# A change to a kernel

A Trainium2 kernel in raw Bass. Each change is traced through the code before it is run; then its result is given, and at the end why.

## The inputs

From the reference program:

~~~python
kernel_name = 'mk_perceiver_d2_seqx_r4_52f1ef'
~~~

The reference program's inputs, by name, type and shape:

~~~text
x: float32 [8, 64, 256]
ctx_1024: float32 [8, 1024, 256]
mask_BxSxS2_bk0: bool [8, 64, 1024]
L0_xattn_Wq: float32 [256, 256]
L0_xattn_Wkv: float32 [512, 256]
L0_xattn_Wo: float32 [256, 256]
L0_xattn_nbias: float32 [1]
L0_attn_W_B: float32 [256, 256]
L0_attn_b_B: float32 [256]
L0_attn_W_C: float32 [256, 256]
L0_attn_b_C: float32 [256]
L0_attn_W_dt1: float32 [256, 64]
L0_attn_b_dt1: float32 [64]
L0_attn_W_dt2: float32 [64, 256]
L0_attn_b_dt2: float32 [256]
L0_attn_omega_base: float32 [256]
L0_attn_D: float32 [256]
L0_attn_W_out: float32 [256, 256]
L0_attn_b_out: float32 [256]
L0_ffn_q_w: float32 [256, 256]
L0_ffn_q_b: float32 [256]
L0_ffn_k_w: float32 [256, 128]
L0_ffn_k_b: float32 [128]
L0_ffn_v_w: float32 [256, 128]
L0_ffn_v_b: float32 [128]
L0_ffn_o_w: float32 [256, 256]
L0_ffn_o_b: float32 [256]
L0_ffn_router_w: float32 [256, 8]
L0_ffn_router_b: float32 [8]
L0_ffn_w1: float32 [8, 256, 512]
L0_ffn_b1: float32 [8, 512]
L0_ffn_w2: float32 [8, 512, 256]
L0_ffn_b2: float32 [8, 256]
L1_xattn_w_q: float32 [256, 1024]
L1_xattn_w_k: float32 [256, 1024]
L1_xattn_w_v: float32 [256, 1024]
L1_xattn_w_o: float32 [1024, 256]
L1_attn_Wq: float32 [256, 512]
L1_attn_bq: float32 [512]
L1_attn_Wk: float32 [256, 512]
L1_attn_bk: float32 [512]
L1_attn_Wv: float32 [256, 512]
L1_attn_bv: float32 [512]
L1_attn_Wo: float32 [512, 256]
L1_attn_bo: float32 [256]
L1_attn_alpha: float32 [8, 64]
L1_attn_aug_param: float32 [1, 8, 64]
L1_attn_ln_scale: float32 [256]
L1_attn_ln_bias: float32 [256]
L1_ffn_Wg: float32 [256, 8]
L1_ffn_bg: float32 [8]
L1_ffn_W1: float32 [8, 256, 1024]
L1_ffn_b1: float32 [8, 1024]
L1_ffn_W2: float32 [8, 1024, 256]
L1_ffn_b2: float32 [8, 256]
~~~

## The kernel

This version passes the check below. Parts that the changes do not touch are left out, as marked.

~~~python
import concourse.bass as bass
from concourse import mybir
from contextlib import ExitStack
F32 = mybir.dt.float32
F32R = mybir.dt.float32r
BF16 = mybir.dt.bfloat16
U8 = mybir.dt.uint8
ALU = mybir.AluOpType
ACT = mybir.ActivationFunctionType
AX = mybir.AxisListType.X
P = 128
B, T, D = 8, 64, 256
NT = B * T
TT = NT // P
DC = D // P
S = 1024
KT = S // P
E = 8
LN_EPS = 1e-5
MAGIC = 12582912.0
def bc(ap, axis, n):
    v = ap.unsqueeze(axis)
    shape = list(v.shape)
    shape[axis] = n
    return v.broadcast_to(shape)
# ... lines 26 to 35 left out
    def step(ins, wait=True):
        count[0] += 1
        ins.then_inc(sem, 1)
        if wait:
            engine.wait_ge(sem, count[0])
# ... lines 41 to 47 left out
        self.ident = self.sb("ident", [P, P])
# ... lines 49 to 56 left out
    def sb(self, name, shape, dt=F32, ctx=None):
        return (ctx or self.ctx).enter_context(self.nc.sbuf_tensor(name, shape, dt))
    def sem(self, name):
        s = self.nc.alloc_semaphore(name=name)
        self.sems.append(s)
        return s
# ... lines 63 to 71 left out
    def bank(self, i):
        return self.ps[i // 2][:, 512 * (i % 2):512 * (i % 2) + 512]
# ... lines 74 to 131 left out
        last = nc.tensor.matmul(out, a[i], b[j], start=start and n == 0, stop=stop and n == 2,
                                skip_group_check=skip)
    return last
def xattn0(core, x_d, ctxT_d, maskT_d, wqT_d, wkvT_d, woT_d, nbias_d):
    nc = core.nc
    H, HD = 16, 16
    HC = P // HD
    RT, HR = 4, 2
    NU, NP = 4, 4
# ... lines 141 to 143 left out
    with ExitStack() as ctx:
        sb = lambda name, shape, dt=F32: core.sb("a_" + name, shape, dt, ctx)
        sem = lambda name: core.sem("a_" + name)
# ... lines 147 to 169 left out
        x_in, wkv_in, w_in, const = sem("x_in"), sem("wkv_in"), sem("w_in"), sem("const")
# ... lines 171 to 180 left out
        o_ready, y_psum, x_out = sem("o_ready"), sem("y_psum"), sem("x_out")
        norm = Norm(core, "a")
        ident, x = core.ident, core.x
# ... lines 184 to 209 left out
        def _(pool):
# ... lines 211 to 216 left out
            step(g.affine_select(out=headmask[:], in_=headmask[:], compare_op=ALU.is_ge, fill=0.0,
                                 base=0, pattern=[[-HD, HC]], channel_multiplier=1))
            step(g.affine_select(out=headmask[:], in_=headmask[:], compare_op=ALU.is_ge, fill=0.0,
                                 base=HD - 1, pattern=[[HD, HC]], channel_multiplier=-1))
# ... lines 221 to 229 left out
        def _(act):
            A = nc.scalar
# ... lines 232 to 370 left out
        def _(pe):
            t = nc.tensor
            w2 = (wkv_hi, wkv_lo)
# ... lines 374 to 393 left out
            def scores(n):
# ... lines 395 to 400 left out
                for c in range(DC):
                    first = 256 * (n % 2) + P * c
                    for r in range(RT):
                        rows = slice(32 * r, 32 * r + 32)
# ... lines 405 to 488 left out
def memory0(core, a):
# ... lines 490 to 494 left out
    with ExitStack() as ctx:
        sb = lambda name, shape, dt=F32: core.sb("b_" + name, shape, dt, ctx)
        sem = lambda name: core.sem("b_" + name)
# ... lines 498 to 512 left out
        base = sb("base", [P, TT, D])
        w_in, const, pool_step, dve_step = sem("w_in"), sem("const"), sem("pool_step"), sem("dve_step")
# ... lines 515 to 519 left out
        ret_ready, y_psum, base_ready, x_out = sem("ret_ready"), sem("y_psum"), sem("base_ready"), sem("x_out")
# ... lines 521 to 550 left out
        def _(act):
# ... lines 552 to 561 left out
            for i in range(len(factors)):
                if i >= NSQ:
                    act.wait_ge(square_used, i - NSQ + 1)
                nc.scalar.activation(flat(square[i % NSQ]), flat(ez), ACT.Square,
                                     bias=shift[:, i:i + 1]).then_inc(square_ready, 1)
# ... lines 567 to 658 left out
class Gate:
    def __init__(self, core, ctx, tag, top, scale):
        self.c, self.top, self.scale, self.tag = core, top, scale, tag
        sb = lambda name, shape: core.sb(tag + name, shape, F32, ctx)
# ... lines 663 to 667 left out
        self.rank = sb("_gate_rank", [P, TT, E])
        self.wT = sb("_gate_wT", [E, NT])
        sem = lambda name: core.sem(tag + "_gate_" + name)
        self.inn, self.const = sem("in"), sem("const")
# ... lines 672 to 682 left out
        V = self.c.nc.vector
# ... lines 684 to 703 left out
        last = V.scalar_tensor_tensor(w[:], self.rank[:], float(self.top), p[:], ALU.is_lt, ALU.mult)
# ... lines 705 to 713 left out
    def scalar(self, act):
        A = self.c.nc.scalar
# ... lines 716 to 725 left out
class Experts:
    LAG, RH, RG = 2, 4, 4
    def __init__(self, core, ctx, tag, gate, hidden, func, in_ready, in_count):
        self.c, self.tag, self.gate, self.func = core, tag, gate, func
        self.F, self.NF = hidden, hidden // P
        self.in_ready, self.in_count = in_ready, in_count
        sb = lambda name, shape, dt=F32: core.sb(tag + name, shape, dt, ctx)
        NF, HF = self.NF, self.NF // 2
        self.HF = HF
        self.w1 = [sb(f"_w1_{i}", [P, DC, HF * P]) for i in range(2)]
        self.w2 = [sb(f"_w2_{i}", [P, HF, D]) for i in range(2)]
        self.w1p = [[sb(f"_w1_{i}_{n}", [P, DC, HF * P], F32R) for n in ("hi", "lo")] for i in range(2)]
        self.w2p = [[sb(f"_w2_{i}_{n}", [P, HF, D], F32R) for n in ("hi", "lo")] for i in range(2)]
        self.b1, self.b2 = sb("_b1", [P, E, NF]), sb("_b2", [E, D])
        self.inp = [sb(f"_in_{n}", [P, DC, NT], F32R) for n in ("hi", "lo")]
        self.h = sb("_h", [P, self.RH, NT])
        self.hp = [sb(f"_h_{n}", [P, self.RG, NT], F32R) for n in ("hi", "lo")]
        sem = lambda name: core.sem(tag + "_" + name)
        self.b_in = sem("b_in")
# ... lines 745 to 748 left out
        self.h_psum, self.h_ready, self.h_hi, self.h_lo = sem("h_psum"), sem("h_ready"), sem("h_hi"), sem("h_lo")
# ... lines 750 to 754 left out
    def load(self, sp, e, i, w1_d, w2_d):
        rows = self.HF * P
        one = slice(e, e + 1) if isinstance(e, int) else bass.ds(e, 1)
# ... lines 758 to 777 left out
    def low(self, pool, e, i):
        raw, (hi, lo) = self.parts()[i]
        pool.wait_ge(self.hi[i], e + 1)
        self.c.nc.gpsimd.tensor_tensor(lo[:], raw[:], hi[:].bitcast(F32), ALU.subtract).then_inc(self.lo[i], 1)
# ... lines 782 to 794 left out
    def high(self, act, e, i):
        raw, (hi, _) = self.parts()[i]
        NF, HF = self.NF, self.HF
        act.wait_ge(self.inn[i], 16 * e + 16)
        if not isinstance(e, int) or e > 0:
            act.wait_ge(self.h_psum if i < 2 else self.y, NF * e - (NF - HF if i % 2 == 0 else 0))
        self.c.nc.scalar.copy(hi[:], raw[:]).then_inc(self.hi[i], 1)
# ... lines 802 to 804 left out
    def scalar(self, act, inT):
        A, NF = self.c.nc.scalar, self.NF
        def body(e):
            for f in range(NF):
# ... lines 809 to 811 left out
                bias = self.b1[:, e, f:f + 1] if isinstance(e, int) else self.b1[:, bass.ds(e, 1), f]
                A.activation(self.h[:, f % self.RH, :], self.c.bank(f % 4), self.func,
                             bias=bias).then_inc(self.h_ready, 1)
# ... lines 815 to 828 left out
    def vector(self, dve, step, inT):
        V, x = self.c.nc.vector, self.c.x
        def low(e, f):
            dve.wait_ge(self.h_hi, self.NF * e + f + 1)
            V.tensor_tensor(self.hp[1][:, f % self.RG, :], self.h[:, f % self.RH, :],
                            self.hp[0][:, f % self.RG, :].bitcast(F32), ALU.subtract).then_inc(self.h_lo, 1)
# ... lines 835 to 858 left out
    def tensor(self, pe):
        t, NF, HF = self.c.nc.tensor, self.NF, self.HF
        def first(e, f):
# ... lines 862 to 908 left out
        self.rw, self.rb, self.w1, self.b1, self.w2, self.b2 = weights
        self.gate = Gate(core, ctx, tag, top, scale)
        self.experts = Experts(core, ctx, tag, self.gate, hidden, func, in_ready, DC)
# ... lines 912 to 945 left out
def ffn0(core, a):
    nc = core.nc
    H, HD = 16, 8
    HP = H // 2
    with ExitStack() as ctx:
        sem = lambda name: core.sem("c_" + name)
# ... lines 952 to 957 left out
        with ExitStack() as inner:
# ... lines 959 to 970 left out
            w_in, const, pool_step, dve_step = sem("w_in"), sem("const"), sem("pool_step"), sem("dve_step")
# ... lines 972 to 991 left out
            def _(pool):
                step = stepper(pool, pool_step)
                step(nc.gpsimd.memset(headmask[:], 1.0))
                step(nc.gpsimd.affine_select(out=headmask[:], in_=headmask[:], compare_op=ALU.is_ge, fill=0.0,
                                             base=0, pattern=[[-HD, H]], channel_multiplier=1))
                nc.gpsimd.affine_select(out=headmask[:], in_=headmask[:], compare_op=ALU.is_ge, fill=0.0,
                                        base=HD - 1, pattern=[[HD, H]], channel_multiplier=-1
# ... lines 999 to 1009 left out
            def _(act):
# ... lines 1011 to 1031 left out
                for c in range(DC):
                    act.wait_ge(m_psum, c + 1)
                    nc.scalar.activation(mlaT[:, c, :], core.bank(2 + c), ACT.Identity,
                                         bias=bo[:, c:c + 1]).then_inc(mlaT_ready, 1)
# ... lines 1036 to 1128 left out
def xattn1(core, a):
    nc = core.nc
    H, HD = 16, 64
    HP = H // 2
    NG = HP // 2
    x, xn, xnT = core.x, core.xn, core.xnT
    with ExitStack() as ctx:
# ... lines 1136 to 1140 left out
        def one(v, b):
# ... lines 1142 to 1146 left out
        with ExitStack() as inner:
# ... lines 1148 to 1156 left out
            NB = 4
# ... lines 1158 to 1198 left out
            def _(pe):
# ... lines 1200 to 1209 left out
                for u in range(H * DC):
# ... lines 1211 to 1214 left out
                    rows = slice(HD * (h % 2), HD * (h % 2) + HD)
# ... lines 1216 to 1219 left out
        with ExitStack() as inner:
# ... lines 1221 to 1270 left out
            def _(act):
                def context_features(b):
                    act.wait_ge(t_in, 16 * b + 16)
                    wait_if_positive(act, s_psum, HP * b)
                    for c in range(DC):
                        nc.scalar.copy(cT[0][:, c, :], rawT[:, c, :]).then_inc(t_hi, 1)
                def queries(b, half):
                    cols = slice(HALF * P * half, HALF * P * (half + 1))
                    nc.scalar.copy(qb[0][:, :, cols], queries_of(b, half)).then_inc(qb_hi, 1)
                def context_keys(b):
                    act.wait_ge(n_in, 16 * b + 16)
                    wait_if_positive(act, o_psum, HP * b)
                    for i in range(2):
                        ks = slice(KT // 2 * i, KT // 2 * (i + 1))
                        nc.scalar.copy(cN[0][:, ks, :], raw[:, ks, :]).then_inc(n_hi, 1)
# ... lines 1286 to 1290 left out
                def high(b, p):
                    act.wait_ge(pT_psum, HP * b + p + 1)
                    if p % 2 == 0:
                        wait_if_positive(act, o_psum, HP * b + p - 2)
                    g = (p // 2) % 2
                    nc.scalar.copy(pT[0][:, g, :, P * (p % 2):P * (p % 2) + P],
                                   core.ps[2][:].rearrange("p (k n) -> p k n", n=P)).then_inc(pT_hi, 1)
# ... lines 1298 to 1333 left out
            def _(dve):
                def queries(b, half):
                    cols = slice(HALF * P * half, HALF * P * (half + 1))
                    dve.wait_ge(qb_hi, 2 * b + half + 1)
                    nc.vector.tensor_tensor(qb[1][:, :, cols], queries_of(b, half), qb[0][:, :, cols].bitcast(F32),
                                            ALU.subtract).then_inc(qb_lo, 1)
                def low(b, p):
                    dve.wait_ge(pT_hi, HP * b + p + 1)
                    g = (p // 2) % 2
                    cols = slice(P * (p % 2), P * (p % 2) + P)
                    nc.vector.tensor_tensor(pT[1][:, g, :, cols], core.ps[2][:].rearrange("p (k n) -> p k n", n=P),
                                            pT[0][:, g, :, cols].bitcast(F32), ALU.subtract).then_inc(pT_lo, 1)
# ... lines 1346 to 1378 left out
            def _(pe):
# ... lines 1380 to 1398 left out
                def outputs(b, g, c):
                    pe.wait_ge(pT_lo, HP * b + 2 * g + 2)
                    wait_if_positive(pe, o_read, NG * b + g - 1)
# ... lines 1402 to 1427 left out
        with ExitStack() as inner:
# ... lines 1429 to 1431 left out
            v_psum, oT_act, oT_dve, y_psum, x_out = (sem("v_psum"), sem("oT_act"), sem("oT_dve"), sem("y_psum"),
# ... lines 1433 to 1435 left out
            def _(act):
                for p in range(0, HP, 2):
                    act.wait_ge(v_psum, p + 1)
                    nc.scalar.copy(oT[:, p, :], core.bank(p % 4)).then_inc(oT_act, 1)
            @block.vector
            def _(dve):
# ... lines 1442 to 1444 left out
                for j in range(2):
                    dve.wait_ge(y_psum, j + 1)
# ... lines 1447 to 1450 left out
            def _(pe):
# ... lines 1452 to 1465 left out
                for j in range(TT):
# ... lines 1467 to 1470 left out
                    if j % 2:
                        last.then_inc(y_psum, 1)
def attn1(core, a, mixture):
    nc = core.nc
    H, HD = 8, 64
    HC = H * HD // P
# ... lines 1477 to 1479 left out
    with ExitStack() as ctx:
        sb = lambda name, shape, dt=F32: core.sb("h_" + name, shape, dt, ctx)
        sem = lambda name: core.sem("h_" + name)
# ... lines 1483 to 1493 left out
        at, mx, sm = sb("at", [P, TT, H]), sb("mx", [P, TT]), sb("sm", [P, TT])
        atT = sb("atT", [H, NT])
        y = sb("y", [P, TT, D])
        w_in, const, pool_step, dve_step = sem("w_in"), sem("const"), sem("pool_step"), sem("dve_step")
# ... lines 1498 to 1506 left out
        y_psum, out_ready, x_out, rest_ready = sem("y_psum"), sem("out_ready"), sem("x_out"), sem("rest_ready")
# ... lines 1508 to 1510 left out
        def _(sp):
# ... lines 1512 to 1519 left out
            for dst, src in ((bo, "bo"), (lns, "ln_scale"), (lnb, "ln_bias")):
                sp.dma_start(dst[:], a["L1_attn_" + src].partition_broadcast(P)).then_inc(end_in, 16)
# ... lines 1522 to 1524 left out
        def _(pool):
# ... lines 1526 to 1528 left out
            g.memset(carry[:].rearrange("p (b t) -> p b t", t=T)[:, :, 0:1], 0.0).then_inc(const, 1)
            step(g.memset(sel[:], 1.0))
            step(g.affine_select(out=sel[:], in_=sel[:], compare_op=ALU.is_ge, fill=0.0, base=0,
                                 pattern=[[2 * HD, HC], [-HD, H]], channel_multiplier=1))
            g.affine_select(out=sel[:], in_=sel[:], compare_op=ALU.is_ge, fill=0.0, base=HD - 1,
                            pattern=[[-2 * HD, HC], [HD, H]], channel_multiplier=-1).then_inc(const, 1)
            step(g.memset(selT[:], 1.0))
            step(g.affine_select(out=selT[:], in_=selT[:], compare_op=ALU.is_ge, fill=0.0, base=0,
                                 pattern=[[2 * HD, HC], [1, P]], channel_multiplier=-HD))
            g.affine_select(out=selT[:], in_=selT[:], compare_op=ALU.is_ge, fill=0.0, base=HD - 1,
                            pattern=[[-2 * HD, HC], [-1, P]], channel_multiplier=HD).then_inc(const, 1)
            pool.wait_ge(decay_ready, 1)
            pool.wait_ge(const, 1)
# ... lines 1542 to 1546 left out
            g.tensor_tensor(x[:], x[:], bc(lnb[:], 1, TT), ALU.add).then_inc(x_biased, 1)
# ... lines 1548 to 1553 left out
        def _(act):
            A = nc.scalar
            norm.scalar(act)
            act.wait_ge(w_in, WEIGHTS)
            A.activation(decay[:], alpha[:], ACT.Sigmoid).then_inc(decay_ready, 1)
            for c in range(HC):
                act.wait_ge(q_psum, c + 1)
                A.activation(q[:, c, :], core.bank(2 + c % 2), ACT.Identity, bias=bq[:, c:c + 1]).then_inc(q_ready, 1)
            for c in range(HC):
                act.wait_ge(q_ready, c + 1)
                A.activation(sig[:, c, :], q[:, c, :], ACT.Sigmoid, scale=aug[:, c:c + 1]).then_inc(sig_ready, 1)
            for c in range(HC):
                if c == HC // 2:
                    act.wait_ge(shifted, 1)
                    A.activation(at[:], at[:], ACT.Exp, scale=HD ** -0.5).then_inc(exp_ready, 1)
                act.wait_ge(v_psum, c + 1)
                A.activation(v[:, c, :], core.bank(6 + c % 2), ACT.Identity, bias=bv[:, c:c + 1]).then_inc(v_ready, 1)
            act.wait_ge(atT_psum, 1)
            A.copy(atT[:], core.bank(1)[0:H, :]).then_inc(atT_ready, 1)
            norm2.scalar_std(act)
        @block.vector
        def _(dve):
# ... lines 1576 to 1589 left out
            V.tensor_tensor(at[:], lg, bc(mx[:], 2, H), ALU.subtract).then_inc(shifted, 1)
            dve.wait_ge(exp_ready, 1)
            step(V.reduce_sum(sm[:], at[:], AX))
            step(V.reciprocal(sm[:], sm[:]))
            V.tensor_tensor(at[:], at[:], bc(sm[:], 2, H), ALU.mult).then_inc(at_ready, 1)
# ... lines 1595 to 1604 left out
            for j in range(TT):
                dve.wait_ge(y_psum, j + 1)
# ... lines 1607 to 1609 left out
            step(V.tensor_tensor(y[:], y[:], bc(lns[:], 1, TT), ALU.mult))
# ... lines 1611 to 1613 left out
        def _(pe):
# ... lines 1615 to 1631 left out
            pe.wait_ge(const, 3)
# ... lines 1633 to 1640 left out
            for j in range(TT):
                last = t.transpose(core.bank(1)[0:H, j * P:(j + 1) * P], at[:, j, :], core.ident[:])
# ... lines 1643 to 1647 left out
            for c in range(HC):
                pe.wait_ge(o_ready, c + 1)
                for j in range(TT):
                    last = t.matmul(core.bank(Y_BANKS[j])[:, 0:D], prod[:, c, j * P:(j + 1) * P], wo[:, c, :],
                                    start=c == 0, stop=c == HC - 1, skip_group_check=True)
                    if c == HC - 1:
# ... lines 1654 to 1675 stand in the diff
        self.eye, self.ones = sb("_eye", [P, P], BF16), sb("_ones", [P, P])
        sem = lambda name: core.sem(tag + "_" + name)
        self.gate_in, self.b_in, self.const = sem("gate_in"), sem("b_in"), sem("const")
# ... lines 1679 to 1684 stand in the diff
        sp.dma_start(self.w1[i][:], self.w1_d[one, :, :].rearrange("o (c p) f -> (o p) c f", p=P)
                     ).then_inc(self.w1_in[i], 16)
    def load_w2(self, sp, k, e):
        one = slice(e, e + 1) if isinstance(e, int) else bass.ds(e, 1)
# ... lines 1689 to 1701 stand in the diff
        g = self.c.nc.gpsimd
# ... lines 1703 to 1712 stand in the diff
        step(g.memset(self.tri[:], 1.0))
        g.affine_select(out=self.tri[:], in_=self.tri[:], compare_op=ALU.is_gt, fill=0.0, base=0,
                        pattern=[[1, P]], channel_multiplier=-1).then_inc(self.const, 1)
        step(g.memset(self.eye[:], 0.0))
        g.affine_select(out=self.eye[:], in_=self.eye[:], compare_op=ALU.not_equal, fill=1.0, base=0,
                        pattern=[[-1, P]], channel_multiplier=1).then_inc(self.const, 1)
# ... lines 1719 to 1728 stand in the diff
            cand, best = sb("_cand", [P, TT, E]), sb("_best", [P, TT])
            mine = sb("_mine", [P, TT, E], BF16)
            mineT = sb("_mineT", [E, NT])
            more, extra = sb("_more", [P, E, EXTRA]), sb("_extra", [P, E])
            last_x, first_x, jump = sb("_last_x", [P, E]), sb("_first_x", [P, E]), sb("_jump", [P, E])
            over, place = sb("_over", [P, TT, E]), sb("_place", [P, TT])
            slot = sb("_slot", [P, TT])
            before, owner = sb("_before", [P, EXTRA, E]), sb("_owner", [P, EXTRA])
            expert = sb("_expert", [P, EXTRA], mybir.dt.int32)
            perm = [sb(f"_perm{i}", [P, TT, 2 * P], F32R) for i in range(2)]
# ... lines 1739 to 1745 stand in the diff
            logits, shifted, exped, mine_ready = sem("logits"), sem("shifted"), sem("exped"), sem("mine_ready")
            counts, mineT_psum, mineT_ready = sem("counts"), sem("mineT_psum"), sem("mineT_ready")
# ... lines 1748 to 1778 stand in the diff
                    sp.dma_start(rows[:, 2 * i:2 * i + 2, :], x[:, 2 * i:2 * i + 2, :]).then_inc(stored, 16)
                sp.wait_ge(stored, 32)
            @block.scalar
            def _(act):
                A = nc.scalar
                norm.scalar(act)
                act.wait_ge(norm.xn, TT)
                A.copy(xs[0][:], xn[:]).then_inc(xs_hi, 1)
                act.wait_ge(shifted, 1)
                A.activation(ex[:], lg[:], ACT.Exp).then_inc(exped, 1)
                act.wait_ge(mineT_psum, 1)
# ... lines 1790 to 1813 stand in the diff
                step = stepper(dve, dve_step)
                norm.vector(dve, step)
                dve.wait_ge(xs_hi, 1)
                V.tensor_tensor(xs[1][:], xn[:], xs[0][:].bitcast(F32), ALU.subtract).then_inc(xs_lo, 1)
                dve.wait_ge(self.const, self.CONSTANTS)
# ... lines 1819 to 1821 left out
                step(V.tensor_tensor(lg[:], by_expert(slice(0, TT * E)), bc(self.rb[:], 1, TT), ALU.add))
                step(V.reduce_max(mx[:], lg[:], AX))
                V.tensor_tensor(lg[:], lg[:], bc(mx[:], 2, E), ALU.subtract).then_inc(shifted, 1)
                dve.wait_ge(shifted, 1)
                step(V.scalar_tensor_tensor(cand[:], lg[:], 0.0, bc(self.order[:], 1, TT), ALU.is_ge, ALU.mult))
                step(V.tensor_reduce(best[:], cand[:], AX, ALU.min))
                V.tensor_tensor(mine[:], bc(self.order[:], 1, TT), bc(best[:], 2, E),
                                ALU.is_equal).then_inc(mine_ready, 1)
                dve.wait_ge(counts, 1)
                rank, total = by_expert(slice(32, 64)), route_bank[:, 64:64 + E]
                step(V.tensor_tensor(more[:], bc(total, 2, EXTRA), bc(self.steps[:], 1, E), ALU.is_gt))
# ... lines 1833 to 1845 stand in the diff
                        dve.wait_ge(g_psum, g - 1)
                    for j in range(TT):
                        V.tensor_scalar(perm[g % 2][:, j, :], self.slots[:, 2 * P * g:2 * P * g + 2 * P],
                                        slot[:, j:j + 1], None, ALU.is_equal).then_inc(perm_ready, 1)
                def gathered(g):
                    dve.wait_ge(g_psum, g + 1)
                    if g >= 2:
                        dve.wait_ge(h_psum, 4 * (g - 1))
                    V.tensor_copy(xg[g % 2][:], gather_bank.rearrange("p (c n) -> p c n", c=DC)).then_inc(xg_ready, 1)
                def scatter_map(k):
                    if k >= 2:
                        dve.wait_ge(placed, k - 1)
                    V.tensor_scalar(permT[k % 2][:], slotrow[:], self.rows[:, k:k + 1], None,
                                    ALU.is_equal).then_inc(permT_ready, 1)
                gather_map(0)
                for j in range(TT):
                    V.tensor_scalar(diag[:, j, :], core.ident[:], slot[:, j:j + 1], None,
                                    ALU.mult).then_inc(diag_ready, 1)
                gathered(0)
                gather_map(1)
                step(V.tensor_tensor(before[:], bc(last_x[:], 1, EXTRA), bc(self.index[:], 2, E), ALU.is_le))
                step(V.reduce_sum(owner[:], before[:], AX))
                V.tensor_scalar(expert[:], owner[:], float(E - 1), None, ALU.min).then_inc(expert_ready, 1)
                dve.wait_ge(exped, 1)
                step(V.reduce_sum(sm[:], ex[:], AX), False)
                step(V.reduce_max(top[:], ex[:], AX))
                step(V.reciprocal(sm[:], sm[:]))
# ... lines 1873 to 1890 stand in the diff
            @block.tensor
            def _(pe):
                t = nc.tensor
# ... lines 1894 to 1900 left out
                pe.wait_ge(self.const, self.CONSTANTS)
                pe.wait_ge(mine_ready, 1)
                for j in range(TT):
                    for i in range(j + 1):
                        t.matmul(route_bank[:, 32 + j * E:32 + (j + 1) * E], self.tri[:] if i == j else self.one[:],
                                 mine[:, i, :], start=i == 0, stop=i == j)
                for i in range(TT):
                    last = t.matmul(route_bank[:, 64:64 + E], self.one[:], mine[:, i, :], start=i == 0,
                                    stop=i == TT - 1)
                last.then_inc(counts, 1)
                for j in range(TT):
                    last = t.matmul(y_bank[0:E, j * P:(j + 1) * P], mine[:, j, :], self.eye[:], start=True, stop=True)
                last.then_inc(mineT_psum, 1)
                core.warm(6, 16)
                def gather(g):
                    pe.wait_ge(perm_ready, TT * (g + 1))
                    if g >= 1:
                        pe.wait_ge(xg_ready, g)
                    for c in range(DC):
                        for j in range(TT):
                            for i in range(2):
                                last = t.matmul(gather_bank[:, 2 * P * c:2 * P * c + 2 * P],
# ... lines 1923 to 1958 stand in the diff
                pe.wait_ge(diag_ready, TT)
                for j in range(TT):
# ... lines 1961 to 1979 stand in the diff
        mixture = Routed(core, ctx, "k", [a["L1_ffn_" + n] for n in ("Wg", "bg", "W1", "b1", "W2", "b2")], norm, out)
        attn1(core, a, mixture)
        mixture.run()
def program(nc, a, out):
    with ExitStack() as ctx:
        core = Core(nc, ctx)
# ... lines 1986 to 1992 left out
def layout(inputs):
# ... lines 1994 to 1996 left out
    a["x"] = a["x"].reshape(NT, D)
# ... lines 1998 to 2000 left out
        a["L0_xattn_" + n] = a["L0_xattn_" + n].T
    a["L0_xattn_Wo"] = a["L0_xattn_Wo"].T.reshape(2, 4, 2, 16, D).transpose(1, 3, 0, 2, 4).reshape(64, 4 * D)
    a["L0_ffn_q_w"] = a["L0_ffn_q_w"].reshape(D, 16, 2, 8)[:, :, 0, :].reshape(D, P)
# ... lines 2004 to 2010 stand in the diff
    return {k: np.ascontiguousarray(v) for k, v in a.items()}
def kernel(**inputs):
    import concourse.bacc as bacc
# ... lines 2014 to 2018 left out
    out = nc.dram_tensor("out_x", (NT, D), F32, kind="ExternalOutput").ap()
# ... lines 2020 to 2022 left out
~~~

## The check

Each version is built for the chip and then run in the instruction-level simulator with its race detector on. The run must end, and the outputs must be finite and agree with the reference within bounds. A version can fail by a data race, a semaphore race, a deadlock, NaN or inf, wrong values, a read of memory that it has not written, or a refusal by the build. The simulator fills memory that was never written with NaN and refuses most reads of bytes that still belong to an earlier tile. The race detector takes semaphore waits and drains, with what follows from them, as order. Queue order serves between TensorE's matmuls and transposes, except in the row-tile case below; on another engine it does not order a compute instruction's write after an earlier compute instruction's read, whatever the distance. It also counts as data races, when nothing orders them, two engines on one PSUM bank and 32-partition quadrant, reads included; two matmuls from different row tiles of one tiling mode into one bank and quadrant; and two Pool instructions in which different Q7 cores both read or both write the same 16 partitions, the cores being counted from each operand's start partition. A wait on an engine's compute instruction covers its earlier compute instructions. Most reads of SBUF or PSUM bytes last written under another tensor's name are refused, padding included.

## Change 1, to the kernel above

~~~diff
--- before.py
+++ after.py
@@ -1654,22 +1654,23 @@
                         last.then_inc(y_psum, 1)
 class Routed:
     RING = 6
+    BS = 64
     def __init__(self, core, ctx, tag, weights, norm, out_d):
         self.c, self.tag, self.norm, self.out_d = core, tag, norm, out_d
         self.rw_d, self.rb_d, self.w1_d, self.b1_d, self.w2_d, self.b2_d = weights
         self.F = 8 * P
         self.NF = self.F // P
-        self.EXTRA = (NT - 1) // P
+        self.EXTRA = (NT - 1) // self.BS
         self.NB = E + self.EXTRA
-        self.NG = (self.NB + 1) // 2
+        self.NP = (self.NB + 1) // 2
+        self.NG = (self.NP + 1) // 2
         sb = lambda name, shape, dt=F32: core.sb(tag + name, shape, dt, ctx)
         self.w1 = [sb(f"_w1_{i}", [P, DC, self.F]) for i in range(self.RING)]
         self.w2 = [sb(f"_w2_{i}", [P, self.NF, D]) for i in range(self.RING)]
-        self.b1, self.b2 = sb("_b1", [P, E, self.NF]), sb("_b2", [E, D])
-        self.b1x = sb("_b1x", [P, self.EXTRA, self.NF])
+        self.b1 = [sb(f"_b1_{i}", [P, self.F]) for i in range(self.RING // 2 - 1)]
         self.rw, self.rb = sb("_gate_w", [P, DC, E]), sb("_gate_b", [P, E])
         self.slots = sb("_slots", [P, 2 * P * self.NG])
-        self.rows = sb("_rows", [P, self.NB])
+        self.rows = sb("_rows", [P, self.NP])
         self.order, self.first = sb("_order", [P, E]), sb("_first", [P, E])
         self.steps, self.index = sb("_steps", [P, self.EXTRA]), sb("_index", [P, self.EXTRA])
         self.tri, self.one = sb("_tri", [P, P], BF16), sb("_one", [P, P], BF16)
@@ -1679,6 +1680,7 @@
         self.pool_step = sem("pool_step")
         self.w1_in = [sem(f"w1_{i}_in") for i in range(self.RING)]
         self.w2_in = [sem(f"w2_{i}_in") for i in range(self.RING)]
+        self.b1_in = [sem(f"b1_{i}_in") for i in range(self.RING // 2)]
     def load_w1(self, sp, k, e):
         one = slice(e, e + 1) if isinstance(e, int) else bass.ds(e, 1)
         i = k % self.RING
@@ -1689,13 +1691,22 @@
         i = k % self.RING
         sp.dma_start(self.w2[i][:], self.w2_d[one, :, :].rearrange("o (f p) d -> (o p) f d", p=P)
                      ).then_inc(self.w2_in[i], 16)
+    def load_b1(self, sp, k, e):
+        one = slice(e, e + 1) if isinstance(e, int) else bass.ds(e, 1)
+        p, first = k // 2, self.BS * (k % 2)
+        i = p % (self.RING // 2)
+        sp.dma_start(self.b1[i][first:first + self.BS, :],
+                     self.b1_d[one, :].rearrange("o f -> (o f)").partition_broadcast(self.BS)
+                     ).then_inc(self.b1_in[i], 16)
+    def blocks(self, p):
+        return [k for k in (2 * p, 2 * p + 1) if k < self.NB]
     def prepare_sync(self, sp):
         sp.dma_start(self.rw[:], self.rw_d.rearrange("(c p) e -> p c e", p=P)).then_inc(self.gate_in, 16)
         sp.dma_start(self.rb[:], self.rb_d.partition_broadcast(P)).then_inc(self.gate_in, 16)
-        sp.dma_start(self.b1[:], self.b1_d.rearrange("p (e f) -> p e f", e=E)).then_inc(self.b_in, 16)
-        sp.dma_start(self.b2[:], self.b2_d).then_inc(self.b_in, 16)
         for k in range(self.RING):
             self.load_w1(sp, k, k)
+            if k < self.RING - 2:
+                self.load_b1(sp, k, k)
             self.load_w2(sp, k, k)
     CONSTANTS = 10
     def prepare_gpsimd(self, pool):
@@ -1703,10 +1714,10 @@
         step = stepper(pool, self.pool_step)
         exact = dict(allow_small_or_imprecise_dtypes=True)
         g.iota(self.slots[:], [[1, 2 * P * self.NG]], base=0, channel_multiplier=0, **exact).then_inc(self.const, 1)
-        g.iota(self.rows[:], [[P, self.NB]], base=0, channel_multiplier=1, **exact).then_inc(self.const, 1)
+        g.iota(self.rows[:], [[P, self.NP]], base=0, channel_multiplier=1, **exact).then_inc(self.const, 1)
         g.iota(self.order[:], [[1, E]], base=-E, channel_multiplier=0, **exact).then_inc(self.const, 1)
-        g.iota(self.first[:], [[-P, E]], base=(E - 1) * P, channel_multiplier=0, **exact).then_inc(self.const, 1)
-        g.iota(self.steps[:], [[P, self.EXTRA]], base=P, channel_multiplier=0, **exact).then_inc(self.const, 1)
+        g.iota(self.first[:], [[-self.BS, E]], base=(E - 1) * self.BS, channel_multiplier=0, **exact).then_inc(self.const, 1)
+        g.iota(self.steps[:], [[self.BS, self.EXTRA]], base=self.BS, channel_multiplier=0, **exact).then_inc(self.const, 1)
         g.iota(self.index[:], [[1, self.EXTRA]], base=0, channel_multiplier=0, **exact).then_inc(self.const, 1)
         g.memset(self.one[:], 1.0).then_inc(self.const, 1)
         g.memset(self.ones[:], 1.0).then_inc(self.const, 1)
@@ -1719,10 +1730,15 @@
     def run(self):
         core, nc, norm, tag = self.c, self.c.nc, self.norm, self.tag
         x, xn, xnT = core.x, core.xn, core.xnT
-        NB, NG, NF, RING, EXTRA = self.NB, self.NG, self.NF, self.RING, self.EXTRA
+        NP, NG, NF, RING, EXTRA, BS = self.NP, self.NG, self.NF, self.RING, self.EXTRA, self.BS
+        NCH = 2 * NP
+        RP = RING // 2
+        rows_of = lambda p: BS * len(self.blocks(p))
         with ExitStack() as ctx:
             sb = lambda name, shape, dt=F32: core.sb(tag + name, shape, dt, ctx)
             sem = lambda name: core.sem(tag + "_" + name)
+            self.b1.append(sb("_b1_last", [P, self.F]))
+            self.b2 = sb("_b2", [E, D])
             xs = [sb("_x_" + n, [P, TT, D], F32R) for n in ("hi", "lo")]
             lg, ex = sb("_lg", [P, TT, E]), sb("_ex", [P, TT, E])
             mx, sm, top = sb("_mx", [P, TT]), sb("_sm", [P, TT]), sb("_top", [P, TT])
@@ -1739,7 +1755,8 @@
             permT = [sb(f"_permT{i}", [P, NT], F32R) for i in range(2)]
             diag, slotrow = sb("_diag", [P, TT, P]), sb("_slotrow", [P, NT])
             xg = [sb(f"_xg{i}", [P, DC, 2 * P]) for i in range(2)]
-            h = [sb(f"_h{i}", [P, NF, P]) for i in range(2)]
+            h = [sb(f"_h{i}", [P, 4 * P]) for i in range(2)]
+            hT = [sb(f"_hT{i}", [P, 4, P]) for i in range(2)]
             y = [[sb(f"_y{i}_{n}", [P, D], F32R) for n in ("hi", "lo")] for i in range(2)]
             dve_step = sem("dve_step")
             xs_hi, xs_lo = sem("xs_hi"), sem("xs_lo")
@@ -1748,31 +1765,36 @@
             expert_ready, diag_ready = sem("expert_ready"), sem("diag_ready")
             row_psum, row_ready = sem("row_psum"), sem("row_ready")
             perm_ready, permT_ready = sem("perm_ready"), sem("permT_ready")
-            g_psum, xg_ready, h_psum, h_ready = sem("g_psum"), sem("xg_ready"), sem("h_psum"), sem("h_ready")
-            y_psum, y_hi, y_lo, placed, b1x_in = (sem("y_psum"), sem("y_hi"), sem("y_lo"), sem("placed"),
-                                                  sem("b1x_in"))
+            g_psum, xg_ready, h_psum, h_biased = sem("g_psum"), sem("xg_ready"), sem("h_psum"), sem("h_biased")
+            h_ready, hT_psum, hT_ready, y_psum = sem("h_ready"), sem("hT_psum"), sem("hT_ready"), sem("y_psum")
+            y_hi, y_lo, placed = sem("y_hi"), sem("y_lo"), sem("placed")
             x_out, stored = sem("x_out"), sem("stored")
             gather_bank, y_bank, route_bank = core.bank(0), core.bank(1), core.bank(7)
-            h_bank = lambda n: core.bank(2 + n % 3)
+            h_bank = lambda n: core.bank(2 + n % 2)
+            hT_bank = lambda n: core.bank(4 if n % 2 == 0 else 7)
             acc = lambda j: core.bank(5 + j // 2)[:, D * (j % 2):D * (j % 2) + D]
             block = ctx.enter_context(nc.Block())
             @block.sync
             def _(sp):
-                def reload(k, e):
-                    sp.wait_ge(h_psum, 2 * (k - RING + 1))
-                    self.load_w1(sp, k, e)
-                    sp.wait_ge(y_psum, k - RING + 1)
-                    self.load_w2(sp, k, e)
-                for k in range(RING, E):
-                    reload(k, k)
+                def reload(p, experts):
+                    sp.wait_ge(h_psum, 2 * (p - RP + 1))
+                    for k, e in zip(self.blocks(p), experts):
+                        self.load_w1(sp, k, e)
+                    sp.wait_ge(h_biased, 2 * (p - RP + 1))
+                    for k, e in zip(self.blocks(p), experts):
+                        self.load_b1(sp, k, e)
+                    sp.wait_ge(y_psum, 2 * (p - RP + 1))
+                    for k, e in zip(self.blocks(p), experts):
+                        self.load_w2(sp, k, e)
+                sp.dma_start(self.b2[:], self.b2_d).then_inc(self.b_in, 16)
+                for k in self.blocks(RP - 1):
+                    self.load_b1(sp, k, k)
+                for p in range(RP, E // 2):
+                    reload(p, (2 * p, 2 * p + 1))
                 sp.wait_ge(expert_ready, 1)
                 chosen = [sp.value_load(expert[0:1, i:i + 1], min_val=0, max_val=E - 1) for i in range(EXTRA)]
-                for i in range(EXTRA):
-                    sp.dma_start(self.b1x[:, i:i + 1, :],
-                                 self.b1_d.rearrange("p (e f) -> p e f", e=E)[:, bass.ds(chosen[i], 1), :]
-                                 ).then_inc(b1x_in, 16)
-                for i in range(EXTRA):
-                    reload(E + i, chosen[i])
+                for p in range(E // 2, NP):
+                    reload(p, chosen[2 * p - E:2 * p - E + 2])
                 rows = self.out_d.rearrange("(j p) d -> p j d", p=P)
                 for i in range(2):
                     sp.wait_ge(x_out, 2 * i + 2)
@@ -1790,24 +1812,28 @@
                 A.copy(mineT[:], y_bank[0:E, :]).then_inc(mineT_ready, 1)
                 act.wait_ge(row_psum, 1)
                 A.copy(slotrow[:], route_bank).then_inc(row_ready, 1)
-                act.wait_ge(self.b_in, 32)
-                for k in range(NB + 1):
-                    if k < NB:
-                        if k == E:
-                            act.wait_ge(b1x_in, 16 * EXTRA)
-                        if k >= 2:
-                            act.wait_ge(y_psum, k - 1)
-                        for f in range(NF):
-                            if f % 4 == 0:
-                                act.wait_ge(h_psum, 2 * k + f // 4 + 1)
-                            bias = self.b1[:, k, f:f + 1] if k < E else self.b1x[:, k - E, f:f + 1]
-                            A.activation(h[k % 2][:, f, :], h_bank(2 * k + f // 4)[:, P * (f % 4):P * (f % 4) + P],
-                                         ACT.Silu, bias=bias).then_inc(h_ready, 1)
-                    if k >= 1:
-                        act.wait_ge(y_psum, k)
-                        if k >= 3:
-                            act.wait_ge(placed, k - 2)
-                        A.copy(y[(k - 1) % 2][0][:], y_bank[:, 0:D]).then_inc(y_hi, 1)
+                def turned(n):
+                    act.wait_ge(hT_psum, n + 1)
+                    if n >= 2:
+                        act.wait_ge(y_psum, n - 1)
+                    rows = rows_of(n // 2)
+                    A.copy(hT[n % 2][:, :, 0:rows],
+                           hT_bank(n)[:, 0:4 * rows].rearrange("p (f n) -> p f n", f=4)).then_inc(hT_ready, 1)
+                def high(p):
+                    act.wait_ge(y_psum, 2 * p + 2)
+                    if p >= 2:
+                        act.wait_ge(placed, p - 1)
+                    rows = rows_of(p)
+                    A.copy(y[p % 2][0][0:rows, :], y_bank[0:rows, 0:D]).then_inc(y_hi, 1)
+                for n in range(NCH + 3):
+                    if n >= 4 and n % 2 == 0:
+                        high((n - 4) // 2)
+                    if 1 <= n <= NCH:
+                        turned(n - 1)
+                    if n < NCH:
+                        act.wait_ge(h_biased, n + 1)
+                        rows = rows_of(n // 2)
+                        A.activation(h[n % 2][0:rows, :], h[n % 2][0:rows, :], ACT.Silu).then_inc(h_ready, 1)
             @block.vector
             def _(dve):
                 V = nc.vector
@@ -1833,13 +1859,13 @@
                 step(V.reduce_sum(extra[:], more[:], AX))
                 step(V.tensor_tensor_scan(last_x[:], self.ones[:, 0:E], extra[:], 0.0, ALU.mult, ALU.add))
                 step(V.tensor_tensor(first_x[:], last_x[:], extra[:], ALU.subtract))
-                step(V.scalar_tensor_tensor(jump[:], first_x[:], float(P), self.first[:], ALU.mult, ALU.add))
-                step(V.scalar_tensor_tensor(over[:], rank, float(P), bc(jump[:], 1, TT), ALU.is_ge, ALU.mult))
+                step(V.scalar_tensor_tensor(jump[:], first_x[:], float(BS), self.first[:], ALU.mult, ALU.add))
+                step(V.scalar_tensor_tensor(over[:], rank, float(BS), bc(jump[:], 1, TT), ALU.is_ge, ALU.mult))
                 step(V.tensor_tensor(over[:], over[:], rank, ALU.add))
                 dve.wait_ge(mine_ready, 1)
                 step(V.tensor_tensor(over[:], over[:], mine[:], ALU.mult))
                 step(V.reduce_sum(place[:], over[:], AX))
-                step(V.tensor_scalar(best[:], best[:], float(P), float(E * P), ALU.mult, ALU.add))
+                step(V.tensor_scalar(best[:], best[:], float(BS), float(E * BS), ALU.mult, ALU.add))
                 step(V.tensor_tensor(slot[:], best[:], place[:], ALU.add))
                 def gather_map(g):
                     if g >= 2:
@@ -1873,18 +1899,34 @@
                 step(V.tensor_tensor(top[:], top[:], sm[:], ALU.mult))
                 dve.wait_ge(row_ready, 1)
                 scatter_map(0)
-                for k in range(NB + 1):
-                    if k % 2 == 0 and k // 2 + 1 < NG:
-                        gathered(k // 2 + 1)
-                    if k % 2 == 0 and k // 2 + 2 < NG:
-                        gather_map(k // 2 + 2)
-                    if k >= 1:
-                        dve.wait_ge(y_hi, k)
-                        V.tensor_tensor(y[(k - 1) % 2][1][:], y_bank[:, 0:D], y[(k - 1) % 2][0][:].bitcast(F32),
-                                        ALU.subtract).then_inc(y_lo, 1)
-                    if k + 1 < NB:
-                        scatter_map(k + 1)
-                dve.wait_ge(placed, NB)
+                def biased(n):
+                    p, i = n // 2, n % 2
+                    dve.wait_ge(h_psum, n + 1)
+                    if i == 0:
+                        dve.wait_ge(self.b1_in[p % RP], 32 * (p // RP) + 16 * len(self.blocks(p)))
+                    if n >= 2:
+                        dve.wait_ge(hT_psum, n - 1)
+                    rows = rows_of(p)
+                    V.tensor_tensor(h[n % 2][0:rows, :], h_bank(n)[0:rows, :],
+                                    self.b1[p % RP][0:rows, 4 * P * i:4 * P * i + 4 * P], ALU.add
+                                    ).then_inc(h_biased, 1)
+                def low(p):
+                    dve.wait_ge(y_hi, p + 1)
+                    rows = rows_of(p)
+                    V.tensor_tensor(y[p % 2][1][0:rows, :], y_bank[0:rows, 0:D],
+                                    y[p % 2][0][0:rows, :].bitcast(F32), ALU.subtract).then_inc(y_lo, 1)
+                for n in range(NCH + 3):
+                    if n >= 4 and n % 2 == 0:
+                        low((n - 4) // 2)
+                    if n < NCH:
+                        biased(n)
+                    if n % 4 == 1 and n // 4 + 1 < NG:
+                        gathered(n // 4 + 1)
+                    if n % 4 == 2 and n // 4 + 2 < NG:
+                        gather_map(n // 4 + 2)
+                    if n % 2 == 1 and (n + 1) // 2 < NP:
+                        scatter_map((n + 1) // 2)
+                dve.wait_ge(placed, NP)
                 for j in range(TT):
                     V.scalar_tensor_tensor(x[:, j, :], acc(j), top[:, j:j + 1], x[:, j, :], ALU.mult,
                                            ALU.add).then_inc(x_out, 1)
@@ -1923,36 +1965,55 @@
                                                 xs[i][:, j, c * P:(c + 1) * P], perm[g % 2][:, j, :],
                                                 start=j == 0 and i == 0, stop=j == TT - 1 and i == 1)
                     last.then_inc(g_psum, 1)
-                def hidden(k):
-                    pe.wait_ge(xg_ready, k // 2 + 1)
-                    pe.wait_ge(self.w1_in[k % RING], 16 * (k // RING) + 16)
-                    block_cols = slice(P * (k % 2), P * (k % 2) + P)
-                    for f in range(NF):
-                        n = 2 * k + f // 4
-                        if f % 4 == 0 and n >= 3:
-                            pe.wait_ge(h_ready, 4 * (n - 2))
-                        for c in range(DC):
-                            last = t.matmul(h_bank(n)[:, P * (f % 4):P * (f % 4) + P],
-                                            self.w1[k % RING][:, c, f * P:(f + 1) * P],
-                                            xg[(k // 2) % 2][:, c, block_cols], start=c == 0, stop=c == DC - 1)
-                        if f % 4 == 3:
-                            last.then_inc(h_psum, 1)
-                def output(k):
-                    pe.wait_ge(self.w2_in[k % RING], 16 * (k // RING) + 16)
-                    pe.wait_ge(h_ready, NF * (k + 1))
-                    if k >= 1:
-                        pe.wait_ge(y_lo, k)
-                    for f in range(NF):
-                        last = t.matmul(y_bank[:, 0:D], h[k % 2][:, f, :], self.w2[k % RING][:, f, :], start=f == 0,
-                                        stop=f == NF - 1)
+                def hidden(n):
+                    p, i = n // 2, n % 2
+                    if i == 0:
+                        pe.wait_ge(xg_ready, p // 2 + 1)
+                        for k in self.blocks(p):
+                            pe.wait_ge(self.w1_in[k % RING], 16 * (k // RING) + 16)
+                    if n >= 2:
+                        pe.wait_ge(h_biased, n - 1)
+                    for c in range(DC):
+                        for k in self.blocks(p):
+                            first, at = P * (p % 2) + BS * (k % 2), BS * (k % 2)
+                            last = t.matmul(h_bank(n)[at:at + BS, :], xg[(p // 2) % 2][:, c, first:first + BS],
+                                            self.w1[k % RING][:, c, 4 * P * i:4 * P * i + 4 * P], start=c == 0,
+                                            stop=c == DC - 1)
+                    last.then_inc(h_psum, 1)
+                def turn(n):
+                    pe.wait_ge(h_ready, n + 1)
+                    if n == 1:
+                        pe.wait_ge(row_ready, 1)
+                    if n >= 2:
+                        pe.wait_ge(hT_ready, n - 1)
+                    rows = rows_of(n // 2)
+                    for f in range(4):
+                        last = t.transpose(hT_bank(n)[:, rows * f:rows * f + rows], h[n % 2][0:rows, f * P:(f + 1) * P],
+                                           core.ident[0:rows, 0:rows])
+                    last.then_inc(hT_psum, 1)
+                def output(n):
+                    p, i = n // 2, n % 2
+                    pe.wait_ge(hT_ready, n + 1)
+                    if i == 0:
+                        for k in self.blocks(p):
+                            pe.wait_ge(self.w2_in[k % RING], 16 * (k // RING) + 16)
+                        if p >= 1:
+                            pe.wait_ge(y_lo, p)
+                    for f in range(4):
+                        for k in self.blocks(p):
+                            at = BS * (k % 2)
+                            last = t.matmul(y_bank[at:at + BS, 0:D], hT[n % 2][:, f, at:at + BS],
+                                            self.w2[k % RING][:, 4 * i + f, :], start=i == 0 and f == 0,
+                                            stop=i == 1 and f == 3)
                     last.then_inc(y_psum, 1)
                 def scatter(k):
                     pe.wait_ge(permT_ready, k + 1)
                     pe.wait_ge(y_lo, k + 1)
+                    rows = rows_of(k)
                     for j in range(TT):
                         for i in range(2):
-                            last = t.matmul(acc(j), permT[k % 2][:, j * P:(j + 1) * P], y[k % 2][i][:], start=False,
-                                            stop=k == NB - 1 and i == 1, skip_group_check=True)
+                            last = t.matmul(acc(j), permT[k % 2][0:rows, j * P:(j + 1) * P], y[k % 2][i][0:rows, :],
+                                            start=False, stop=k == NP - 1 and i == 1, skip_group_check=True)
                     last.then_inc(placed, 1)
                 pe.wait_ge(xs_lo, 1)
                 gather(0)
@@ -1961,19 +2022,21 @@
                     last = t.matmul(route_bank[:, j * P:(j + 1) * P], self.ones[:], diag[:, j, :], start=True, stop=True)
                 last.then_inc(row_psum, 1)
                 pe.wait_ge(mineT_ready, 1)
-                pe.wait_ge(self.b_in, 32)
+                pe.wait_ge(self.b_in, 16)
                 for j in range(TT):
                     t.matmul(acc(j), mineT[:, j * P:(j + 1) * P], self.b2[:], start=j % 2 == 0, stop=False,
                              skip_group_check=True)
-                for k in range(NB + 2):
-                    if k < NB:
-                        hidden(k)
-                    if k % 2 == 0 and k // 2 + 1 < NG:
-                        gather(k // 2 + 1)
-                    if 1 <= k <= NB:
-                        output(k - 1)
-                    if k >= 2:
-                        scatter(k - 2)
+                for n in range(NCH + 3):
+                    if n < NCH:
+                        hidden(n)
+                    if 1 <= n <= NCH:
+                        turn(n - 1)
+                    if 2 <= n <= NCH + 1:
+                        output(n - 2)
+                    if n % 4 == 1 and n // 4 + 1 < NG:
+                        gather(n // 4 + 1)
+                    if n >= 4 and n % 2 == 0:
+                        scatter((n - 4) // 2)
 def attn1_ffn1(core, a, out):
     with ExitStack() as ctx:
         norm = Norm(core, "j")
@@ -2004,7 +2067,7 @@
     a["L0_ffn_q_b"] = a["L0_ffn_q_b"].reshape(16, 2, 8)[:, 0, :].reshape(P)
     a["L1_xattn_w_k"] = a["L1_xattn_w_k"].T
     for n in ("L0_attn_b_B", "L0_attn_b_C", "L0_attn_b_dt2", "L0_attn_omega_base", "L0_ffn_o_b", "L0_ffn_q_b",
-              "L0_ffn_k_b", "L0_ffn_b1", "L1_ffn_b1", "L1_attn_bq", "L1_attn_bk", "L1_attn_bv",
+              "L0_ffn_k_b", "L0_ffn_b1", "L1_attn_bq", "L1_attn_bk", "L1_attn_bv",
               "L1_attn_alpha", "L1_attn_aug_param"):
         a[n] = a[n].reshape(-1, P).T
     a["L0_attn_b_dt1"] = a["L0_attn_b_dt1"].reshape(-1, 1)
~~~

### Trace

1. The diff in order, for NT=512.
   - Constants: BS=64, so EXTRA=511//64=7, NB=15, NP=8, NG=4, RING=6, RP=3.
   - `b1`: two [P,1024] tiles early and a third in `run`, semaphores `b1_in[0..2]`, new `load_b1`. `b1x` is gone, `b2` moves to `run`.
   - Iotas `rows`, `first`, `steps` change their step to 64 or their count.
   - `h` becomes two [P,512] tiles; `hT` is new, two [P,4,128] tiles.
   - Semaphores `h_biased`, `hT_psum`, `hT_ready` are added and `b1x_in` removed. Banks: h 2/3, hT 4/7.
   - SP: `reload` works per pair of blocks.
   - ACT: `turned`, `high`, in-place Silu. DVE: slot arithmetic, `biased`, `low`, new loop. PE: `hidden`, `turn`, `output`, `scatter`, new loop.
   - Layout: `L1_ffn_b1` is no longer transposed.

2. Slot arithmetic. An expert e with rank below 64 gets (e-8)*64+512+rank = 64e+rank. For rank 64 or more, `jump` = 64*first_x + 448 - 64e is added, giving 512+64*first_x+(rank-64), which is block 8+first_x onward. Extras sum to at most 7. `rows` gives 128p+partition for pair p, and `slots` has 1024 columns for 960 slots. The numbers agree.

3. Bias loads. Prepare loads k=0..3 into `b1[0]` and `b1[1]`; `run` loads k=4,5 into the appended `b1[2]`, each into 64 rows. The wait is `32 * (p // RP) + 16 * len(self.blocks(p))`: p=0 gives 32, p=4 gives 64, p=7 gives 64+16=80. Slot 1 receives 32+32+16=80. Reuse waits `h_biased >= 2 * (p - RP + 1)`, so p=3 waits for chunks 0 and 1, the readers of `b1[0]`. Both halves are required before the read, so one increment cannot stand in for the other. `b2` is loaded in `run`, and PE waits `b_in` 16, its only load. These close.

4. Weight reload. p=3 waits `h_psum` 2 for w1 and `y_psum` 2 for w2, both counted per chunk, two per pair. p=4..7 take `chosen[0:2]` up to `chosen[6:8]`, and the last holds one entry against one block. PE waits 16*(k//6)+16 per block. Closed.

5. Operands of `hidden`. lhsT is [128,64] and rhs [128,512], with output at partitions 0:64 or 64:128 of one bank. Is the interleaving of two open groups harmful? The Trainium skill's PSUM page says that `first_mm` clears bits per bank and written quadrant, and that groups in different quadrants are independent. The two blocks write quadrants 0-1 and 2-3, so the values survive. Both use all 128 contraction rows, so no second row tile appears. The same holds for `output` on bank 1.

6. Last pair, p=7: rows=64. The transposes take `h[0:64, 128 cols]` and `ident[0:64,0:64]`, write 64 columns each, and `turned` copies 256 columns as 4x64. `output` reads columns 0:64, and `scatter` contracts over 64 rows. Nothing unwritten is read.

7. Bank 7: `turn(1)` waits `row_ready` 1, so ACT's copy of `route_bank` is over. Later, `turn(n)` waits `hT_ready` n-1, the copy of chunk n-2. `hidden(n)` waits `h_biased` n-1 before reusing bank 2 or 3. `biased(n)` waits `hT_psum` n-1 before reusing `h[n%2]`. `turned(n)` waits `y_psum` n-1 before reusing `hT[n%2]`. No unordered pair appears there.

8. Space. Weights are 96 KiB, the new b1 tiles 12 KiB, and the printed `run` tiles about 44 KiB. The early growth is 8192 for b1, minus 2048 for `slots`, 1024 for `b2` and about 350 for the old biases, nearly 4.7 KiB. The attention tiles are partly left out, so no total can be formed.

9. The three loops by hand, starting state: DVE has done `gathered(0)`, `gather_map(1)`, `scatter_map(0)`; PE has done `gather(0)`.
   - n=0: PE `hidden(0)`; DVE `biased(0)`; ACT Silu 0, so `h_ready`=1.
   - n=1: PE `hidden(1)`, `turn(0)`, `gather(1)` (perm_ready 8, xg_ready 1 present). DVE `biased(1)`, `gathered(1)`, `scatter_map(1)` without a `placed` wait. ACT `turned(0)`, Silu 1.
   - n=2: PE `hidden(2)`, `turn(1)`, `output(0)`. DVE `biased(2)`, `gather_map(2)` (g_psum 1 present). ACT `turned(1)`, Silu 2.
   - n=3: PE `hidden(3)`, `turn(2)`, `output(1)`, so `y_psum`=2. DVE `biased(3)`, then, as `(n + 1) // 2` is 2, `scatter_map(2)`.

10. Can DVE pass `scatter_map(2)`? Its code is `if k >= 2: dve.wait_ge(placed, k - 1)`, thus `placed` >= 1. The only increment is `last.then_inc(placed, 1)` in `scatter`. `scatter(0)` stands at PE n=4, and it waits `pe.wait_ge(y_lo, k + 1)`, thus `y_lo` >= 1. `y_lo` is raised only by `low`, and `low(0)` is called on DVE at n=4 by `if n >= 4 and n % 2 == 0: low((n - 4) // 2)`. That is after `scatter_map(2)` at n=3 in DVE's own program.

11. Does anything else break that ring? ACT at n=4 runs `high(0)`, whose `y_psum` 2 is present, so `y_hi` becomes 1, but DVE is not there to use it. PE at n=4 passes `hidden(4)` (xg_ready 2, h_biased 3) and `turn(3)` (h_ready 4 from Silu 3, after `biased(3)`). It then stops in `output(2)`, where p=1 waits `y_lo` 1, already before `scatter(0)`. So DVE waits for `placed` 1, PE for `y_lo` 1, and `y_lo` 1 lies behind DVE's wait. The removed loop ran subtraction 0 at k=1 before `scatter_map(2)` in the same trip, so it had no such ring.

12. The wait is independent of timing and data: `permT` has two slots and the third map is asked for one trip before `low(0)`. A build refusal is only a remote possibility, resting on unseen space. No race or wrong value is met before n=3. The forecast is a deadlock of DVE on `placed` >= 1 against PE on `y_lo` >= 1.

Verdict before the run: it deadlocks (chance of passing: 2 in 100).

### Result

The version deadlocked.

~~~text
DeadlockException: Deadlock detected!
simulate(): machine quiescent with 40 timeline(s) still parked — deadlock:
  core 0 I-7550: parked on SemWait { wait: SyncWait { sync_type: semaphore, id: 227, ant_name: Some("k_y_psum"), wait_mode: sem_ge_imm, wait_value: Some(4), wait_reg: None }, receive_overhead_ns: 0 }
  core 0 I-7656: parked on SemWait { wait: SyncWait { sync_type: semaphore, id: 223, ant_name: Some("k_h_biased"), wait_mode: sem_ge_imm, wait_value: Some(5), wait_reg: None }, receive_overhead_ns: 8 }
  core 0 I-7853: parked on SemWait { wait: SyncWait { sync_type: semaphore, id: 230, ant_name: Some("k_placed"), wait_mode: sem_ge_imm, wait_value: Some(1), wait_reg: None }, receive_overhead_ns: 7 }
  core 0 I-8136: parked on SemWait { wait: SyncWait { sync_type: semaphore, id: 229, ant_name: Some("k_y_lo"), wait_mode: sem_ge_imm, wait_value: Some(1), wait_reg: None }, receive_overhead_ns: 29 }
[cut]
~~~

## Trying a fix

Steps 9 to 11 found it: `k_placed` >= 1 is the third map's wait and `k_y_lo` >= 1 is `output(2)`'s. A repair must ask for map k only after `low(k - 2)` in DVE's order, yet before `scatter(k)`; trip 2k + 1 meets both.

~~~diff
--- before.py
+++ after.py
@@ -1925,6 +1925,6 @@
                     if n % 4 == 2 and n // 4 + 2 < NG:
                         gather_map(n // 4 + 2)
-                    if n % 2 == 1 and (n + 1) // 2 < NP:
-                        scatter_map((n + 1) // 2)
+                    if n % 2 == 1 and 1 <= n // 2 < NP:
+                        scatter_map(n // 2)
                 dve.wait_ge(placed, NP)
                 for j in range(TT):
~~~

Map k now comes at DVE trip 2k + 1, after `low(k - 2)` at trip 2k. Its wait for `placed` k - 1 is met by PE's trip 2k, and `scatter(k)` stands at trip 2k + 4. Maps 1 to 7 fall on trips 3 to 15, and map 0 is not repeated. Buffers and space are unchanged. The remaining risk is a fault beyond trip 4, chiefly in the weight reloads or the 64-row last pair; the waits recounted there close. Chance of passing: 89 in 100.

The patched version passed the check.

The pass confirms the new order: map k follows `low(k - 2)`, and all eight pairs, the 64-row last one included, met the check's bounds; the patched version was not run on a chip. The patch cures the fault and keeps the whole change. It gives up two trips of the maps' lead over `scatter(k)`. The even trip 2k, directly after `low(k - 2)`, would also serve. The "must" before the patch holds while `permT` has two slots and the maps stay on DVE: with a third slot, map k would wait for `scatter(k - 3)`, which needs only `low(k - 3)`, and it could stay at trip 2k - 1 if the space allowed (not run).

## Why change 1 failed

The deciding rule is in the code: each engine issues its waits in program order, so a wait for a freed slot must not stand ahead of the step that the freeing consumer needs. The old loop kept to this by running the subtraction before `scatter_map(k + 1)` in one trip. The Trainium skill's page on debugging hangs lists an unsatisfiable set of semaphore waits as a cause of hangs, so a chip would hang too (not run).

The trace in hindsight. Steps 9 to 11 decided it and hold: they walk the three loops to the ring that the message prints. Step 11 also has ACT past `high(0)` at n=4, in line with its park on `h_biased` 5. Step 8 rested on left-out attention tiles and formed no total; the run reached the simulator, so the space doubt there and the build refusal left open in step 12 are settled for this version. The interleaved groups of step 5, closed by the quadrant rule, stand unchanged in the patched version, which passed. The trace named no second fault, and the run showed none.

To carry over. When a loop is re-pipelined and a stage gets more trips of delay, recheck each producer that waits for a ring slot to be freed: it must come after every step of its own engine that the freeing consumer needs, directly or through another engine.
